# A change to a kernel

A Trainium2 kernel in raw Bass. Each change is traced through the code before it is run; then its result is given, and at the end why.

## The inputs

From the reference program:

~~~python
kernel_name = 'mk_adaln_ffn_d1_seqx_r4_7d5846'
~~~

The reference program's inputs, by name, type and shape:

~~~text
x: float32 [64, 64, 1024]
cond_128: float32 [64, 128]
L0_cond_W0: float32 [128, 128]
L0_cond_b0: float32 [128]
L0_cond_W1: float32 [128, 128]
L0_cond_b1: float32 [128]
L0_cond_W2: float32 [128, 8]
L0_cond_b2: float32 [8]
L0_cond_weight: float32 [8, 64, 64, 1]
L0_cond_bias_k: float32 [8, 64]
L0_ffn_weight: float32 [1024, 1024]
L0_ffn_bias: float32 [1024]
L0_ffn_lora_A: float32 [3, 16, 1024]
L0_ffn_lora_B: float32 [3, 1024, 16]
L0_ffn_lora_start_indices: int32 [4]
~~~

## The kernel

This version passes the check below.

~~~python
from contextlib import ExitStack
import concourse.bass as bass
from concourse import mybir
BATCH = 64
CHAN = 64
HID = 1024
EMB = 128
NMIX = 8
NLORA = 3
RANK = 16
P = 128
NPAIR = P // CHAN
TILES = BATCH // NPAIR
KC = HID // P
HALF = 512
NH = HID // HALF
LR = NLORA * RANK
LOW = 64
SLOTS = 4
GROUP = 2
GROWS = GROUP * P
BANK_KC = HALF // P
NBANK = KC // BANK_KC
REP = P // NMIX
OG = CHAN // REP
COND_PARTS = {"cond": BATCH, "w0": P, "w1": P, "w2": NMIX, "b0": 1, "b1": 1}
DOWN_CHUNK = 1
FIRST_DOWN_CHUNK = 5
def adaln_ffn(nc, x, cond_pack, b2, mixw, bias_k, w_t, ffn_bias, lora_a_t, lora_b_t, starts, out):
    F32 = mybir.dt.float32
    F32R = mybir.dt.float32r
    I32 = mybir.dt.int32
    ALU = mybir.AluOpType
    ACT = mybir.ActivationFunctionType
    AX_X = mybir.AxisListType.X
    agg_b_dram = nc.dram_tensor("agg_b_scratch", [BATCH, CHAN], F32, kind="Internal").ap()
    ctx = ExitStack()
    with ctx:
        def sb(name, shape, dt=F32):
            return ctx.enter_context(nc.sbuf_tensor(name, shape, dt))
        def ps(name, shape):
            return ctx.enter_context(nc.psum_tensor(name, shape, F32))
        def sem(name):
            return ctx.enter_context(nc.semaphore(name))
        w_hi = sb("w_hi", [P, KC, HID], F32R)
        w_lo = sb("w_lo", [P, KC, HID], F32R)
        w_stage = sb("w_stage", [P, SLOTS, HID])
        x_tile = sb("x_tile", [P, SLOTS, HID])
        u_hi = sb("u_hi", [P, SLOTS // GROUP, KC, GROWS], F32R)
        u_lo = sb("u_lo", [P, SLOTS // GROUP, KC, GROWS], F32R)
        u_sum = sb("u_sum", [P, NBANK, BANK_KC, P])
        out_tile = sb("out_tile", [P, 2, HID])
        mix_blk = sb("mix_blk", [P, TILES, P])
        agg_b_all = sb("agg_b_all", [P, BATCH * CHAN])
        a_stage = sb("a_stage", [P, KC, LR])
        a_parts = sb("a_parts", [P, KC, P], F32R)
        b_stage = sb("b_stage", [P, HID])
        b_hi = sb("b_hi", [P, HID], F32R)
        b_lo = sb("b_lo", [P, HID], F32R)
        t_low_a = sb("t_low_a", [LR, GROWS])
        t_sum = sb("t_sum", [LR, GROWS])
        t_masked = sb("t_masked", [LR, GROWS])
        t_parts = sb("t_parts", [P, 2, GROWS], F32R)
        cond_all = sb("cond_all", [P, sum(COND_PARTS.values())])
        cond_part, at = {}, 0
        for name, width in COND_PARTS.items():
            cond_part[name] = cond_all[:, at:at + width]
            at += width
        warm = sb("warm", [P, 1])
        b2_sb = sb("b2_sb", [BATCH, NMIX])
        h1 = sb("h1", [P, BATCH])
        h2 = sb("h2", [P, BATCH])
        logits = sb("logits", [BATCH, NMIX])
        top = sb("top", [BATCH, 1])
        neg_top = sb("neg_top", [BATCH, 1])
        expd = sb("expd", [BATCH, NMIX])
        exp_sum = sb("exp_sum", [BATCH, 1])
        exp_inv = sb("exp_inv", [BATCH, 1])
        att_rep = sb("att_rep", [BATCH, REP, NMIX])
        att_diag = sb("att_diag", [P, REP, BATCH])
        diag = sb("diag", [P, REP])
        ident = sb("ident", [BATCH, BATCH])
        mixw_sb = sb("mixw_sb", [P, OG, 2, CHAN])
        bias_k_sb = sb("bias_k_sb", [NMIX, CHAN])
        agg_b_sb = sb("agg_b_sb", [BATCH, CHAN])
        starts_i = sb("starts_i", [LR, 2], I32)
        starts_f = sb("starts_f", [LR, 2])
        batch_i = sb("batch_i", [LR, BATCH], I32)
        batch_f = sb("batch_f", [LR, BATCH])
        want = sb("want", [LR, 2])
        mask_a = sb("mask_a", [LR, BATCH])
        mask_b = sb("mask_b", [LR, BATCH])
        mask = sb("mask", [LR, BATCH])
        out_ps = [[ps(f"out_ps{i}{h}", [P, HALF]) for h in range(NH)] for i in range(2)]
        mix_ps = [ps(f"mix_ps{h}", [P, BANK_KC, P]) for h in range(NBANK)]
        t_ps = ps("t_ps", [P, GROWS])
        cond_ps = ps("cond_ps", [P, HALF])
        setup_ps = [out_ps[0][0], out_ps[0][1], out_ps[1][0], out_ps[1][1]]
        x_in = [sem(f"x_in{s}") for s in range(SLOTS)]
        w_in = [sem(f"w_in{s}") for s in range(SLOTS)]
        cond_in = sem("cond_in")
        b2_in = sem("b2_in")
        warm_ready = sem("warm_ready")
        warmed = sem("warmed")
        mixw_in = sem("mixw_in")
        bias_k_in = sem("bias_k_in")
        starts_in = sem("starts_in")
        a_in = sem("a_in")
        b_in = sem("b_in")
        consts_begun = sem("consts_begun")
        diag_made = sem("diag_made")
        ident_made = sem("ident_made")
        want_made = sem("want_made")
        b_cleared = sem("b_cleared")
        h1_summed = sem("h1_summed")
        h1_ready = sem("h1_ready")
        h2_summed = sem("h2_summed")
        h2_ready = sem("h2_ready")
        logits_summed = sem("logits_summed")
        logits_ready = sem("logits_ready")
        top_ready = sem("top_ready")
        exp_ready = sem("exp_ready")
        soft = sem("soft")
        att_ready = sem("att_ready")
        att_t_summed = sem("att_t_summed")
        diag_ready = sem("diag_ready")
        agg_b_summed = sem("agg_b_summed")
        agg_b_ready = sem("agg_b_ready")
        agg_b_out = sem("agg_b_out")
        agg_b_in = [sem(f"agg_b_in{n}") for n in range(2)]
        mixw_summed = sem("mixw_summed")
        mixw_used = sem("mixw_used")
        blk_cleared = sem("blk_cleared")
        blk_even = sem("blk_even")
        blk_odd = sem("blk_odd")
        starts_ready = sem("starts_ready")
        mask_parts = sem("mask_parts")
        mask_ready = sem("mask_ready")
        parts_cleared = sem("parts_cleared")
        w_hi_ready = sem("w_hi_ready")
        w_lo_ready = sem("w_lo_ready")
        a_hi_ready = sem("a_hi_ready")
        a_lo_ready = sem("a_lo_ready")
        b_hi_ready = sem("b_hi_ready")
        b_lo_ready = sem("b_lo_ready")
        mix_done = sem("mix_done")
        u_summed = sem("u_summed")
        u_hi_ready = sem("u_hi_ready")
        u_lo_ready = sem("u_lo_ready")
        t_done = sem("t_done")
        t_low_copied = sem("t_low_copied")
        t_summed = sem("t_summed")
        t_masked_ready = sem("t_masked_ready")
        t_hi_ready = sem("t_hi_ready")
        t_lo_ready = sem("t_lo_ready")
        tile_done = sem("tile_done")
        tile_added = sem("tile_added")
        stored = [sem(f"stored{i}") for i in range(2)]
        block = ctx.enter_context(nc.Block())
        def all_steps(engine, step):
            for s in range(SLOTS):
                step(s, s)
            with engine.Fori(1, TILES // SLOTS - 1) as turn:
                for s in range(SLOTS):
                    step(turn * SLOTS + s, s)
            for s in range(SLOTS):
                step(TILES - SLOTS + s, s)
        def is_first(j, count):
            return isinstance(j, int) and j < count
        def has_next(j):
            return not isinstance(j, int) or j + GROUP < TILES
        @block.sync
        def _(sp):
            sp.dma_start(cond_all[:], cond_pack).then_inc(cond_in, 16)
            sp.dma_start(b2_sb[:], b2.to_broadcast([BATCH, NMIX])).then_inc(b2_in, 16)
            sp.dma_start(bias_k_sb[:], bias_k).then_inc(bias_k_in, 16)
            for half in range(2):
                sp.dma_start(mixw_sb[:, :, half, :], mixw).then_inc(mixw_in, 16)
            def load_w(c):
                if c >= SLOTS:
                    sp.wait_ge(w_hi_ready, c - SLOTS + 1)
                    sp.wait_ge(w_lo_ready, c - SLOTS + 1)
                sp.dma_start(w_stage[:, c % SLOTS, :], w_t[c]).then_inc(w_in[c % SLOTS], 16)
            for c in range(SLOTS):
                load_w(c)
            for s in range(GROUP):
                sp.dma_start(x_tile[:, s, :], x[s]).then_inc(x_in[s], 16)
            def spread_agg_b(n, lo, hi):
                sp.dma_start(agg_b_all[:, lo * CHAN:hi * CHAN],
                             agg_b_dram[lo:hi, :].rearrange("(a b) c -> a (b c)", a=1)
                             .to_broadcast([P, (hi - lo) * CHAN])).then_inc(agg_b_in[n], 16)
            sp.wait_ge(agg_b_ready, 1)
            sp.dma_start(agg_b_dram, agg_b_sb[:]).then_inc(agg_b_out, 16)
            sp.wait_ge(agg_b_out, 16)
            spread_agg_b(0, 0, SLOTS * NPAIR)
            for s in range(GROUP, SLOTS):
                sp.dma_start(x_tile[:, s, :], x[s]).then_inc(x_in[s], 16)
            for c in range(SLOTS, KC):
                load_w(c)
            spread_agg_b(1, SLOTS * NPAIR, BATCH)
            def step(j, s):
                sp.wait_ge(tile_added, j + 1)
                sp.dma_start(out[j], out_tile[:, s % 2, :]).then_inc(stored[s % 2], 16)
                if not isinstance(j, int) or j + SLOTS < TILES:
                    sp.dma_start(x_tile[:, s, :], x[j + SLOTS]).then_inc(x_in[s], 16)
            all_steps(sp, step)
            for i in range(2):
                sp.wait_ge(stored[i], 16 * TILES // 2)
        @block.gpsimd
        def _(pool):
            pool.memset(diag[:], 1.0).then_inc(consts_begun, 1)
            pool.wait_ge(consts_begun, 1)
            pool.affine_select(out=diag[:], in_=diag[:], compare_op=ALU.is_ge, fill=0.0, base=0,
                               pattern=[[-NMIX, REP]], channel_multiplier=1).then_inc(consts_begun, 1)
            pool.wait_ge(consts_begun, 2)
            pool.affine_select(out=diag[:], in_=diag[:], compare_op=ALU.is_ge, fill=0.0, base=NMIX - 1,
                               pattern=[[NMIX, REP]], channel_multiplier=-1).then_inc(diag_made, 1)
            pool.memset(ident[:], 0.0).then_inc(consts_begun, 1)
            pool.wait_ge(consts_begun, 3)
            pool.affine_select(out=ident[:], in_=ident[:], compare_op=ALU.not_equal, fill=1.0, base=0,
                               pattern=[[-1, BATCH]], channel_multiplier=1).then_inc(ident_made, 1)
            pool.memset(b_stage[:], 0.0).then_inc(b_cleared, 1)
            pool.dma_start(starts_i[:, 0:1], starts[2:3, :].to_broadcast([LR, 1])).then_inc(starts_in, 16)
            pool.dma_start(starts_i[0:RANK, 1:2], starts[1:2, :].to_broadcast([RANK, 1])).then_inc(starts_in, 16)
            pool.dma_start(starts_i[RANK:LR, 1:2], starts[3:4, :].to_broadcast([LR - RANK, 1])).then_inc(starts_in, 16)
            pool.dma_start(a_stage[:], lora_a_t).then_inc(a_in, 16)
            pool.wait_ge(b_cleared, 1)
            pool.dma_start(b_stage[0:LR, :], lora_b_t).then_inc(b_in, 16)
            pool.dma_start(b_stage[LR:LR + 1, :], ffn_bias).then_inc(b_in, 16)
            pool.dma_start(b_stage[LOW:LOW + LR, :], lora_b_t).then_inc(b_in, 16)
            pool.memset(a_parts[:].bitcast(F32), 0.0).then_inc(parts_cleared, 1)
            pool.wait_ge(parts_cleared, 1)
            pool.memset(t_parts[32:LOW, :, :].bitcast(F32), 1.0).then_inc(parts_cleared, 1)
            pool.wait_ge(parts_cleared, 2)
            pool.memset(t_parts[P - 32:P, :, :].bitcast(F32), 0.0).then_inc(parts_cleared, 1)
            pool.wait_ge(parts_cleared, 3)
            pool.iota(batch_i[:], [[1, BATCH]], 0, 0).then_inc(want_made, 1)
            pool.memset(want[:], 1.0).then_inc(consts_begun, 1)
            pool.wait_ge(consts_begun, 4)
            pool.affine_select(out=want[:, 0:1], in_=want[:, 0:1], compare_op=ALU.is_ge, fill=0.0,
                               base=RANK - 1, pattern=[[0, 1]], channel_multiplier=-1).then_inc(want_made, 1)
            pool.affine_select(out=want[:, 1:2], in_=want[:, 1:2], compare_op=ALU.is_ge, fill=0.0,
                               base=-RANK, pattern=[[0, 1]], channel_multiplier=1).then_inc(consts_begun, 1)
            pool.wait_ge(consts_begun, 5)
            pool.affine_select(out=want[:, 1:2], in_=want[:, 1:2], compare_op=ALU.is_ge, fill=0.0,
                               base=2 * RANK - 1, pattern=[[0, 1]], channel_multiplier=-1).then_inc(want_made, 1)
        @block.scalar
        def _(act):
            act.wait_ge(warm_ready, 1)
            act.activation(warm[:, 0:1], warm[:, 0:1], ACT.Gelu).then_inc(warmed, 1)
            act.wait_ge(h1_summed, 1)
            act.activation(h1[:], cond_ps[:, 0:BATCH], ACT.Gelu, bias=cond_part["b0"]).then_inc(h1_ready, 1)
            act.wait_ge(h2_summed, 1)
            act.activation(h2[:], cond_ps[:, BATCH:2 * BATCH], ACT.Gelu, bias=cond_part["b1"]).then_inc(h2_ready, 1)
            act.wait_ge(warmed, 1)
            act.activation(warm[:, 0:1], warm[:, 0:1], ACT.Exp).then_inc(warmed, 1)
            act.wait_ge(top_ready, 1)
            act.activation(expd[:], logits[:], ACT.Exp, bias=neg_top[:, 0:1],
                           accum_out=exp_sum[:, 0:1]).then_inc(exp_ready, 1)
            act.wait_ge(agg_b_summed, 1)
            act.activation(agg_b_sb[:], cond_ps[0:BATCH, 256:256 + CHAN], ACT.Copy).then_inc(agg_b_ready, 1)
            def w_high(c):
                act.wait_ge(w_in[c % SLOTS], 16 * (c // SLOTS + 1))
                act.activation(w_hi[:, c, :], w_stage[:, c % SLOTS, :], ACT.Copy).then_inc(w_hi_ready, 1)
            def blk_odd_part(n):
                act.wait_ge(mixw_summed, n + 1)
                q, h = n // 2, n % 2
                lo = CHAN + q * REP + h * REP // 2
                act.activation(mix_blk[CHAN:P, :, lo:lo + REP // 2].rearrange("p t o -> p o t"),
                               setup_ps[n % 4][CHAN:P, :].rearrange("p (o t b) -> p o t b", b=2, t=TILES)[:, :, :, 1],
                               ACT.Copy).then_inc(blk_odd, 1)
            act.wait_ge(blk_cleared, 2)
            for n in range(2 * OG):
                blk_odd_part(n)
                if n in (2, 5):
                    w_high(n // 3)
            def u_high(j, s):
                for h in range(NBANK):
                    act.wait_ge(u_summed, NBANK * j + h + 1)
                    act.activation(u_hi[:, s // GROUP, h * BANK_KC:(h + 1) * BANK_KC, (s % GROUP) * P:(s % GROUP + 1) * P],
                                   u_sum[:, h, :, :], ACT.Copy).then_inc(u_hi_ready, 1)
            w_high(2)
            u_high(0, 0)
            w_high(3)
            u_high(1, 1)
            act.wait_ge(parts_cleared, 3)
            act.wait_ge(a_in, 16)
            act.activation(a_parts[:, :, 0:LR], a_stage[:], ACT.Copy).then_inc(a_hi_ready, 1)
            for c in range(SLOTS, KC):
                w_high(c)
            act.wait_ge(b_in, 48)
            act.activation(b_hi[:], b_stage[:], ACT.Copy).then_inc(b_hi_ready, 1)
            def step(j, s):
                if s % GROUP == 0:
                    g = j // GROUP
                    act.wait_ge(t_done, g + 1)
                    act.activation(t_low_a[:], t_ps[LOW:LOW + LR, :], ACT.Copy).then_inc(t_low_copied, 1)
                    act.wait_ge(t_masked_ready, g + 1)
                    act.activation(t_parts[0:LR, s // GROUP, :], t_masked[:], ACT.Copy).then_inc(t_hi_ready, 1)
                if has_next(j):
                    u_high(j + GROUP, (s + GROUP) % SLOTS)
            all_steps(act, step)
        @block.vector
        def _(dve):
            dve.memset(warm[:], 0.0).then_inc(warm_ready, 1)
            dve.memset(mix_blk[0:CHAN, :, CHAN:P], 0.0).then_inc(blk_cleared, 1)
            dve.memset(mix_blk[CHAN:P, :, 0:CHAN], 0.0).then_inc(blk_cleared, 1)
            def w_low(c):
                dve.wait_ge(w_hi_ready, c + 1)
                dve.tensor_tensor(w_lo[:, c, :], w_stage[:, c % SLOTS, :], w_hi[:, c, :].bitcast(F32),
                                  ALU.subtract).then_inc(w_lo_ready, 1)
            dve.wait_ge(logits_summed, 1)
            dve.wait_ge(b2_in, 16)
            dve.tensor_tensor(logits[:], cond_ps[0:BATCH, 128:128 + NMIX], b2_sb[:], ALU.add).then_inc(logits_ready, 1)
            dve.wait_ge(logits_ready, 1)
            dve.reduce_max(top[:], logits[:], AX_X).then_inc(soft, 1)
            dve.wait_ge(soft, 1)
            dve.tensor_scalar(neg_top[:], top[:], -1.0, None, ALU.mult).then_inc(top_ready, 1)
            dve.wait_ge(exp_ready, 1)
            dve.reciprocal(exp_inv[:], exp_sum[:]).then_inc(soft, 1)
            dve.wait_ge(soft, 2)
            dve.tensor_scalar(att_rep[:], expd[:].unsqueeze(1).to_broadcast([BATCH, REP, NMIX]),
                              exp_inv[:, 0:1], None, ALU.mult).then_inc(att_ready, 1)
            dve.wait_ge(att_t_summed, 1)
            dve.wait_ge(diag_made, 1)
            for h in range(2):
                groups = slice(h * REP // 2, (h + 1) * REP // 2)
                dve.tensor_tensor(att_diag[:, groups, :],
                                  cond_ps[:, 192:192 + BATCH].unsqueeze(1).to_broadcast([P, REP // 2, BATCH]),
                                  diag[:, groups].unsqueeze(2).to_broadcast([P, REP // 2, BATCH]),
                                  ALU.mult).then_inc(diag_ready, 1)
            for n in range(2 * OG):
                dve.wait_ge(mixw_summed, n + 1)
                q, h = n // 2, n % 2
                lo = q * REP + h * REP // 2
                dve.tensor_copy(mix_blk[0:CHAN, :, lo:lo + REP // 2].rearrange("p t o -> p o t"),
                                setup_ps[n % 4][0:CHAN, :].rearrange("p (o t b) -> p o t b", b=2, t=TILES)[:, :, :, 0]).then_inc(blk_even, 1)
                if n in (2, 5):
                    w_low(n // 3)
            def u_sums(j, s):
                for h in range(NBANK):
                    dve.wait_ge(mix_done, NBANK * j + h + 1)
                    if not is_first(j, 1):
                        dve.wait_ge(u_lo_ready, NBANK * (j - 1) + h + 1)
                    rows = agg_b_all[:, bass.ts(j, P)].unsqueeze(1).to_broadcast([P, BANK_KC, P])
                    dve.tensor_tensor(u_sum[:, h, :, :], mix_ps[h][:], rows, ALU.add).then_inc(u_summed, 1)
            def u_lows(j, s):
                for h in range(NBANK):
                    dve.wait_ge(u_hi_ready, NBANK * j + h + 1)
                    part = (slice(None), s // GROUP, slice(h * BANK_KC, (h + 1) * BANK_KC),
                            slice((s % GROUP) * P, (s % GROUP + 1) * P))
                    dve.tensor_tensor(u_lo[part], u_sum[:, h, :, :], u_hi[part].bitcast(F32),
                                      ALU.subtract).then_inc(u_lo_ready, 1)
            w_low(2)
            dve.wait_ge(agg_b_in[0], 16)
            u_sums(0, 0)
            u_lows(0, 0)
            w_low(3)
            u_sums(1, 1)
            u_lows(1, 1)
            dve.wait_ge(a_hi_ready, 1)
            dve.tensor_tensor(a_parts[:, :, LOW:LOW + LR], a_stage[:], a_parts[:, :, 0:LR].bitcast(F32),
                              ALU.subtract).then_inc(a_lo_ready, 1)
            for c in range(SLOTS, KC):
                w_low(c)
            dve.wait_ge(want_made, 3)
            dve.wait_ge(starts_in, 48)
            dve.tensor_copy(starts_f[:], starts_i[:]).then_inc(starts_ready, 1)
            dve.tensor_copy(batch_f[:], batch_i[:]).then_inc(starts_ready, 1)
            dve.wait_ge(starts_ready, 2)
            dve.tensor_scalar(mask_a[:], batch_f[:], starts_f[:, 0:1], want[:, 0:1], ALU.is_lt, ALU.is_equal).then_inc(mask_parts, 1)
            dve.tensor_scalar(mask_b[:], batch_f[:], starts_f[:, 1:2], want[:, 1:2], ALU.is_lt, ALU.is_equal).then_inc(mask_parts, 1)
            dve.wait_ge(mask_parts, 2)
            dve.tensor_tensor(mask[:], mask_a[:], mask_b[:], ALU.mult).then_inc(mask_ready, 1)
            dve.wait_ge(b_hi_ready, 1)
            dve.tensor_tensor(b_lo[:], b_stage[:], b_hi[:].bitcast(F32), ALU.subtract).then_inc(b_lo_ready, 1)
            def add_x(j, s):
                dve.wait_ge(tile_done, j + 1)
                if not is_first(j, 2):
                    dve.wait_ge(stored[s % 2], (j // 2) * 16 if isinstance(j, int) else (j - s % 2) * 8)
                for h in range(NH):
                    cols = slice(h * HALF, (h + 1) * HALF)
                    last = dve.tensor_tensor(out_tile[:, s % 2, cols], out_ps[s % 2][h][:], x_tile[:, s, cols], ALU.add)
                last.then_inc(tile_added, 1)
            def step(j, s):
                if not is_first(j, 1):
                    add_x(j - 1, (s - 1) % SLOTS)
                if s % GROUP == 0:
                    g = j // GROUP
                    dve.wait_ge(t_low_copied, g + 1)
                    if not is_first(j, 1):
                        dve.wait_ge(t_masked_ready, g)
                        dve.wait_ge(t_lo_ready, g)
                    dve.tensor_tensor(t_sum[:], t_ps[0:LR, :], t_low_a[:], ALU.add).then_inc(t_summed, 1)
                    dve.wait_ge(t_summed, g + 1)
                    own = mask[:, bass.ts(j // GROUP, GROUP * NPAIR)].unsqueeze(2).to_broadcast([LR, GROUP * NPAIR, CHAN])
                    dve.tensor_tensor(t_masked[:].rearrange("p (b c) -> p b c", c=CHAN),
                                      t_sum[:].rearrange("p (b c) -> p b c", c=CHAN), own,
                                      ALU.mult).then_inc(t_masked_ready, 1)
                    dve.wait_ge(t_hi_ready, g + 1)
                    dve.tensor_tensor(t_parts[LOW:LOW + LR, s // GROUP, :], t_masked[:],
                                      t_parts[0:LR, s // GROUP, :].bitcast(F32), ALU.subtract).then_inc(t_lo_ready, 1)
                if has_next(j):
                    if is_first(j, 3) and j == SLOTS - GROUP:
                        dve.wait_ge(agg_b_in[1], 16)
                    u_sums(j + GROUP, (s + GROUP) % SLOTS)
                    u_lows(j + GROUP, (s + GROUP) % SLOTS)
            all_steps(dve, step)
            add_x(TILES - 1, SLOTS - 1)
        @block.tensor
        def _(pe):
            pe.wait_ge(cond_in, 16)
            pe.matmul(cond_ps[:, 0:BATCH], cond_part["w0"], cond_part["cond"], start=True, stop=True).then_inc(h1_summed, 1)
            pe.wait_ge(h1_ready, 1)
            pe.matmul(cond_ps[:, BATCH:2 * BATCH], cond_part["w1"], h1[:], start=True, stop=True).then_inc(h2_summed, 1)
            pe.wait_ge(h2_ready, 1)
            pe.matmul(cond_ps[0:BATCH, 128:128 + NMIX], h2[:], cond_part["w2"], start=True, stop=True).then_inc(logits_summed, 1)
            pe.wait_ge(ident_made, 1)
            pe.wait_ge(att_ready, 1)
            pe.matmul(cond_ps[:, 192:192 + BATCH], att_rep[:].rearrange("b g k -> b (g k)"), ident[:],
                      start=True, stop=True).then_inc(att_t_summed, 1)
            pe.wait_ge(mixw_in, 32)
            for n in range(2 * OG):
                q, h = n // 2, n % 2
                if n < 2:
                    pe.wait_ge(diag_ready, h + 1)
                if n == 1:
                    pe.wait_ge(bias_k_in, 16)
                    pe.matmul(cond_ps[0:BATCH, 256:256 + CHAN], att_diag[0:NMIX, 0, :], bias_k_sb[:],
                              start=True, stop=True).then_inc(agg_b_summed, 1)
                if n >= 4:
                    pe.wait_ge(blk_even, n - 3)
                    pe.wait_ge(blk_odd, n - 3)
                pe.matmul(setup_ps[n % 4][:], mixw_sb[:, q, :, :].rearrange("p a i -> p (a i)"),
                          att_diag[:, h * REP // 2:(h + 1) * REP // 2, :].rearrange("p g b -> p (g b)"),
                          start=True, stop=True).then_inc(mixw_summed, 1)
            def mix_chunk(j, s, c):
                h, k = c // BANK_KC, c % BANK_KC
                if k == 0:
                    if c == 0:
                        if isinstance(j, int):
                            pe.wait_ge(x_in[s], 16 * (j // SLOTS + 1))
                        else:
                            pe.wait_ge(x_in[s], (j - s + SLOTS) * (16 // SLOTS))
                    if not is_first(j, 1):
                        pe.wait_ge(u_summed, NBANK * (j - 1) + h + 1)
                mm = pe.matmul(mix_ps[h][:, k, :], x_tile[:, s, c * P:(c + 1) * P], mix_blk[:, j, :],
                               start=True, stop=True)
                if k == BANK_KC - 1:
                    mm.then_inc(mix_done, 1)
            pe.wait_ge(blk_even, 2 * OG)
            pe.wait_ge(blk_odd, 2 * OG)
            for j in range(GROUP):
                for c in range(KC):
                    mix_chunk(j, j, c)
            def main_chunk(s, c, first_tile):
                lhs = (slice(None), s // GROUP, c, slice((s % GROUP) * P, (s % GROUP + 1) * P))
                if first_tile:
                    pe.wait_ge(w_hi_ready, c + 1)
                    pe.wait_ge(w_lo_ready, c + 1)
                for u_part, w_part in ((u_hi, w_hi), (u_hi, w_lo), (u_lo, w_hi)):
                    for h in range(NH):
                        pe.matmul(out_ps[s % 2][h][:], u_part[lhs], w_part[:, c, h * HALF:(h + 1) * HALF],
                                  start=(c == 0 and u_part is u_hi and w_part is w_hi), stop=False)
            def lora_down(g, parity):
                if not isinstance(g, int) or g > 0:
                    pe.wait_ge(t_summed, g)
                else:
                    pe.wait_ge(a_hi_ready, 1)
                    pe.wait_ge(a_lo_ready, 1)
                pe.wait_ge(u_lo_ready, NBANK * GROUP * (g + 1))
                for c in range(KC):
                    for u_part in (u_hi, u_lo):
                        mm = pe.matmul(t_ps[:], a_parts[:, c, :], u_part[:, parity, c, :],
                                       start=(c == 0 and u_part is u_hi), stop=(c == KC - 1 and u_part is u_lo))
                mm.then_inc(t_done, 1)
            def lora_up(j, s, first_tile):
                if first_tile:
                    pe.wait_ge(b_hi_ready, 1)
                    pe.wait_ge(b_lo_ready, 1)
                if s % GROUP == 0:
                    pe.wait_ge(t_hi_ready, j // GROUP + 1)
                    pe.wait_ge(t_lo_ready, j // GROUP + 1)
                lhs = t_parts[:, s // GROUP, (s % GROUP) * P:(s % GROUP + 1) * P]
                for part in (b_hi, b_lo):
                    for h in range(NH):
                        mm = pe.matmul(out_ps[s % 2][h][:], lhs, part[:, h * HALF:(h + 1) * HALF],
                                       start=False, stop=part is b_lo)
                mm.then_inc(tile_done, 1)
            def step(j, s):
                first_tile = is_first(j, 1)
                pe.wait_ge(u_lo_ready, NBANK * (j + 1))
                if not is_first(j, 2):
                    pe.wait_ge(tile_added, j - 1)
                for c in range(KC):
                    main_chunk(s, c, first_tile)
                    if c == (FIRST_DOWN_CHUNK if first_tile else DOWN_CHUNK) and s % GROUP == 0:
                        lora_down(j // GROUP, s // GROUP)
                    if c < KC // 2 and has_next(j):
                        for m in range(2):
                            mix_chunk(j + GROUP, (s + GROUP) % SLOTS, 2 * c + m)
                lora_up(j, s, first_tile)
            all_steps(pe, step)
def kernel(**inputs):
    import numpy as np
    import concourse.bacc as bacc
    from concourse.bass_utils import run_bass_kernel_spmd
    def layout(a, shape, axes):
        return np.ascontiguousarray(np.transpose(np.reshape(a, shape), axes))
    i = {name: np.asarray(a) for name, a in inputs.items()}
    arrays = {
        "x": i["x"].reshape(TILES, P, HID),
        "cond_pack": np.concatenate([
            np.transpose(i["cond_128"]), i["L0_cond_W0"], i["L0_cond_W1"], i["L0_cond_W2"],
            i["L0_cond_b0"].reshape(P, 1), i["L0_cond_b1"].reshape(P, 1)], axis=1),
        "b2": i["L0_cond_b2"].reshape(1, NMIX),
        "mixw": layout(i["L0_cond_weight"], (NMIX, OG, REP, CHAN), (2, 0, 1, 3)).reshape(P, OG, CHAN),
        "bias_k": i["L0_cond_bias_k"],
        "w_t": layout(i["L0_ffn_weight"], (HID, KC, P), (1, 2, 0)),
        "ffn_bias": i["L0_ffn_bias"].reshape(1, HID),
        "lora_a_t": layout(i["L0_ffn_lora_A"], (LR, KC, P), (2, 1, 0)),
        "lora_b_t": layout(i["L0_ffn_lora_B"], (NLORA, HID, RANK), (0, 2, 1)).reshape(LR, HID),
        "starts": i["L0_ffn_lora_start_indices"].reshape(NLORA + 1, 1),
    }
    arrays = {name: np.ascontiguousarray(a) for name, a in arrays.items()}
    nc = bacc.Bacc("TRN2", target_bir_lowering=False, num_devices=1)
    args = {name: nc.dram_tensor(f"in_{name}", a.shape, mybir.dt.from_np(a.dtype), kind="ExternalInput").ap()
            for name, a in arrays.items()}
    out = nc.dram_tensor("out", (TILES, P, HID), mybir.dt.float32, kind="ExternalOutput").ap()
    adaln_ffn(nc, out=out, **args)
    r = run_bass_kernel_spmd(nc, [{f"in_{name}": a for name, a in arrays.items()}], core_ids=[0])
    return r.results[0]["out"].reshape(BATCH, CHAN, HID)
~~~

## The check

Each version is built for the chip and then run in the instruction-level simulator with its race detector on. The run must end, and the outputs must be finite and agree with the reference within bounds. A version can fail by a data race, a semaphore race, a deadlock, NaN or inf, wrong values, a read of memory that it has not written, or a refusal by the build. The simulator fills memory that was never written with NaN and refuses most reads of bytes that still belong to an earlier tile. The race detector takes semaphore waits and drains, with what follows from them, as order. Queue order serves between TensorE's matmuls and transposes, except in the row-tile case below; on another engine it does not order a compute instruction's write after an earlier compute instruction's read, whatever the distance. It also counts as data races, when nothing orders them, two engines on one PSUM bank and 32-partition quadrant, reads included; two matmuls from different row tiles of one tiling mode into one bank and quadrant; and two Pool instructions in which different Q7 cores both read or both write the same 16 partitions, the cores being counted from each operand's start partition. A wait on an engine's compute instruction covers its earlier compute instructions. Most reads of SBUF or PSUM bytes last written under another tensor's name are refused, padding included.

## Change 1, to the kernel above

~~~diff
--- before.py
+++ after.py
@@ -22,7 +22,8 @@
 BANK_KC = HALF // P
 NBANK = KC // BANK_KC
 REP = P // NMIX
-OG = CHAN // REP
+OSET = REP // NPAIR
+OG = CHAN // OSET
 COND_PARTS = {"cond": BATCH, "w0": P, "w1": P, "w2": NMIX, "b0": 1, "b1": 1}
 DOWN_CHUNK = 1
 FIRST_DOWN_CHUNK = 5
@@ -77,10 +78,11 @@
         exp_sum = sb("exp_sum", [BATCH, 1])
         exp_inv = sb("exp_inv", [BATCH, 1])
         att_rep = sb("att_rep", [BATCH, REP, NMIX])
-        att_diag = sb("att_diag", [P, REP, BATCH])
+        att_t = sb("att_t", [NMIX, BATCH])
+        att_diag = sb("att_diag", [P, OSET, TILES])
         diag = sb("diag", [P, REP])
         ident = sb("ident", [BATCH, BATCH])
-        mixw_sb = sb("mixw_sb", [P, OG, 2, CHAN])
+        mixw_sb = sb("mixw_sb", [P, OG, NPAIR, CHAN])
         bias_k_sb = sb("bias_k_sb", [NMIX, CHAN])
         agg_b_sb = sb("agg_b_sb", [BATCH, CHAN])
         starts_i = sb("starts_i", [LR, 2], I32)
@@ -102,6 +104,7 @@
         b2_in = sem("b2_in")
         warm_ready = sem("warm_ready")
         warmed = sem("warmed")
+        mixw_cleared = sem("mixw_cleared")
         mixw_in = sem("mixw_in")
         bias_k_in = sem("bias_k_in")
         starts_in = sem("starts_in")
@@ -123,13 +126,13 @@
         soft = sem("soft")
         att_ready = sem("att_ready")
         att_t_summed = sem("att_t_summed")
+        att_t_ready = sem("att_t_ready")
         diag_ready = sem("diag_ready")
         agg_b_summed = sem("agg_b_summed")
         agg_b_ready = sem("agg_b_ready")
         agg_b_out = sem("agg_b_out")
         agg_b_in = [sem(f"agg_b_in{n}") for n in range(2)]
         mixw_summed = sem("mixw_summed")
-        mixw_used = sem("mixw_used")
         blk_cleared = sem("blk_cleared")
         blk_even = sem("blk_even")
         blk_odd = sem("blk_odd")
@@ -174,17 +177,18 @@
             sp.dma_start(cond_all[:], cond_pack).then_inc(cond_in, 16)
             sp.dma_start(b2_sb[:], b2.to_broadcast([BATCH, NMIX])).then_inc(b2_in, 16)
             sp.dma_start(bias_k_sb[:], bias_k).then_inc(bias_k_in, 16)
-            for half in range(2):
-                sp.dma_start(mixw_sb[:, :, half, :], mixw).then_inc(mixw_in, 16)
+            sp.wait_ge(mixw_cleared, 1)
+            for b in range(NPAIR):
+                sp.dma_start(mixw_sb[b * CHAN:(b + 1) * CHAN, :, b, :], mixw).then_inc(mixw_in, 16)
             def load_w(c):
                 if c >= SLOTS:
                     sp.wait_ge(w_hi_ready, c - SLOTS + 1)
                     sp.wait_ge(w_lo_ready, c - SLOTS + 1)
                 sp.dma_start(w_stage[:, c % SLOTS, :], w_t[c]).then_inc(w_in[c % SLOTS], 16)
-            for c in range(SLOTS):
-                load_w(c)
             for s in range(GROUP):
                 sp.dma_start(x_tile[:, s, :], x[s]).then_inc(x_in[s], 16)
+                load_w(s)
+            load_w(2)
             def spread_agg_b(n, lo, hi):
                 sp.dma_start(agg_b_all[:, lo * CHAN:hi * CHAN],
                              agg_b_dram[lo:hi, :].rearrange("(a b) c -> a (b c)", a=1)
@@ -193,9 +197,11 @@
             sp.dma_start(agg_b_dram, agg_b_sb[:]).then_inc(agg_b_out, 16)
             sp.wait_ge(agg_b_out, 16)
             spread_agg_b(0, 0, SLOTS * NPAIR)
+            load_w(3)
             for s in range(GROUP, SLOTS):
                 sp.dma_start(x_tile[:, s, :], x[s]).then_inc(x_in[s], 16)
-            for c in range(SLOTS, KC):
+                load_w(s + GROUP)
+            for c in range(KC - GROUP, KC):
                 load_w(c)
             spread_agg_b(1, SLOTS * NPAIR, BATCH)
             def step(j, s):
@@ -208,6 +214,8 @@
                 sp.wait_ge(stored[i], 16 * TILES // 2)
         @block.gpsimd
         def _(pool):
+            pool.memset(mixw_sb[:], 0.0).then_inc(mixw_cleared, 1)
+            pool.wait_ge(mixw_cleared, 1)
             pool.memset(diag[:], 1.0).then_inc(consts_begun, 1)
             pool.wait_ge(consts_begun, 1)
             pool.affine_select(out=diag[:], in_=diag[:], compare_op=ALU.is_ge, fill=0.0, base=0,
@@ -246,6 +254,9 @@
                                base=2 * RANK - 1, pattern=[[0, 1]], channel_multiplier=-1).then_inc(want_made, 1)
         @block.scalar
         def _(act):
+            def w_high(c):
+                act.wait_ge(w_in[c % SLOTS], 16 * (c // SLOTS + 1))
+                act.activation(w_hi[:, c, :], w_stage[:, c % SLOTS, :], ACT.Copy).then_inc(w_hi_ready, 1)
             act.wait_ge(warm_ready, 1)
             act.activation(warm[:, 0:1], warm[:, 0:1], ACT.Gelu).then_inc(warmed, 1)
             act.wait_ge(h1_summed, 1)
@@ -257,23 +268,22 @@
             act.wait_ge(top_ready, 1)
             act.activation(expd[:], logits[:], ACT.Exp, bias=neg_top[:, 0:1],
                            accum_out=exp_sum[:, 0:1]).then_inc(exp_ready, 1)
+            w_high(0)
+            act.wait_ge(diag_ready, 1)
+            act.activation(att_t[:], cond_ps[0:NMIX, 192:192 + BATCH], ACT.Copy).then_inc(att_t_ready, 1)
             act.wait_ge(agg_b_summed, 1)
             act.activation(agg_b_sb[:], cond_ps[0:BATCH, 256:256 + CHAN], ACT.Copy).then_inc(agg_b_ready, 1)
-            def w_high(c):
-                act.wait_ge(w_in[c % SLOTS], 16 * (c // SLOTS + 1))
-                act.activation(w_hi[:, c, :], w_stage[:, c % SLOTS, :], ACT.Copy).then_inc(w_hi_ready, 1)
             def blk_odd_part(n):
                 act.wait_ge(mixw_summed, n + 1)
-                q, h = n // 2, n % 2
-                lo = CHAN + q * REP + h * REP // 2
-                act.activation(mix_blk[CHAN:P, :, lo:lo + REP // 2].rearrange("p t o -> p o t"),
-                               setup_ps[n % 4][CHAN:P, :].rearrange("p (o t b) -> p o t b", b=2, t=TILES)[:, :, :, 1],
+                lo = CHAN + n * 2 * OSET
+                act.activation(mix_blk[CHAN:P, :, lo:lo + 2 * OSET].rearrange("p t o -> p o t"),
+                               setup_ps[n][CHAN:P, :].rearrange("p (o t) -> p o t", t=TILES),
                                ACT.Copy).then_inc(blk_odd, 1)
             act.wait_ge(blk_cleared, 2)
-            for n in range(2 * OG):
+            for n in range(OG // 2):
                 blk_odd_part(n)
-                if n in (2, 5):
-                    w_high(n // 3)
+                if n == 1:
+                    w_high(1)
             def u_high(j, s):
                 for h in range(NBANK):
                     act.wait_ge(u_summed, NBANK * j + h + 1)
@@ -323,20 +333,20 @@
                               exp_inv[:, 0:1], None, ALU.mult).then_inc(att_ready, 1)
             dve.wait_ge(att_t_summed, 1)
             dve.wait_ge(diag_made, 1)
-            for h in range(2):
-                groups = slice(h * REP // 2, (h + 1) * REP // 2)
-                dve.tensor_tensor(att_diag[:, groups, :],
-                                  cond_ps[:, 192:192 + BATCH].unsqueeze(1).to_broadcast([P, REP // 2, BATCH]),
-                                  diag[:, groups].unsqueeze(2).to_broadcast([P, REP // 2, BATCH]),
+            for b in range(NPAIR):
+                rows, groups = slice(b * CHAN, (b + 1) * CHAN), slice(b * OSET, (b + 1) * OSET)
+                own = cond_ps[rows, 192:192 + BATCH].rearrange("p (t b) -> p b t", b=NPAIR)[:, b, :]
+                dve.tensor_tensor(att_diag[rows, :, :], own.unsqueeze(1).to_broadcast([CHAN, OSET, TILES]),
+                                  diag[rows, groups].unsqueeze(2).to_broadcast([CHAN, OSET, TILES]),
                                   ALU.mult).then_inc(diag_ready, 1)
-            for n in range(2 * OG):
+            w_low(0)
+            for n in range(OG // 2):
                 dve.wait_ge(mixw_summed, n + 1)
-                q, h = n // 2, n % 2
-                lo = q * REP + h * REP // 2
-                dve.tensor_copy(mix_blk[0:CHAN, :, lo:lo + REP // 2].rearrange("p t o -> p o t"),
-                                setup_ps[n % 4][0:CHAN, :].rearrange("p (o t b) -> p o t b", b=2, t=TILES)[:, :, :, 0]).then_inc(blk_even, 1)
-                if n in (2, 5):
-                    w_low(n // 3)
+                lo = n * 2 * OSET
+                dve.tensor_copy(mix_blk[0:CHAN, :, lo:lo + 2 * OSET].rearrange("p t o -> p o t"),
+                                setup_ps[n][0:CHAN, :].rearrange("p (o t) -> p o t", t=TILES)).then_inc(blk_even, 1)
+                if n == 2:
+                    w_low(1)
             def u_sums(j, s):
                 for h in range(NBANK):
                     dve.wait_ge(mix_done, NBANK * j + h + 1)
@@ -419,21 +429,19 @@
             pe.wait_ge(att_ready, 1)
             pe.matmul(cond_ps[:, 192:192 + BATCH], att_rep[:].rearrange("b g k -> b (g k)"), ident[:],
                       start=True, stop=True).then_inc(att_t_summed, 1)
-            pe.wait_ge(mixw_in, 32)
-            for n in range(2 * OG):
-                q, h = n // 2, n % 2
-                if n < 2:
-                    pe.wait_ge(diag_ready, h + 1)
-                if n == 1:
+            pe.wait_ge(mixw_in, 16 * NPAIR)
+            pe.wait_ge(diag_ready, NPAIR)
+            for q in range(OG):
+                cols = slice(q % 2 * OSET * TILES, (q % 2 + 1) * OSET * TILES)
+                mm = pe.matmul(setup_ps[q // 2][:, cols], mixw_sb[:, q, :, :].rearrange("p b i -> p (b i)"),
+                               att_diag[:].rearrange("p o t -> p (o t)"), start=True, stop=True)
+                if q % 2 == 1:
+                    mm.then_inc(mixw_summed, 1)
+                if q == 1:
                     pe.wait_ge(bias_k_in, 16)
-                    pe.matmul(cond_ps[0:BATCH, 256:256 + CHAN], att_diag[0:NMIX, 0, :], bias_k_sb[:],
+                    pe.wait_ge(att_t_ready, 1)
+                    pe.matmul(cond_ps[0:BATCH, 256:256 + CHAN], att_t[:], bias_k_sb[:],
                               start=True, stop=True).then_inc(agg_b_summed, 1)
-                if n >= 4:
-                    pe.wait_ge(blk_even, n - 3)
-                    pe.wait_ge(blk_odd, n - 3)
-                pe.matmul(setup_ps[n % 4][:], mixw_sb[:, q, :, :].rearrange("p a i -> p (a i)"),
-                          att_diag[:, h * REP // 2:(h + 1) * REP // 2, :].rearrange("p g b -> p (g b)"),
-                          start=True, stop=True).then_inc(mixw_summed, 1)
             def mix_chunk(j, s, c):
                 h, k = c // BANK_KC, c % BANK_KC
                 if k == 0:
@@ -448,8 +456,8 @@
                                start=True, stop=True)
                 if k == BANK_KC - 1:
                     mm.then_inc(mix_done, 1)
-            pe.wait_ge(blk_even, 2 * OG)
-            pe.wait_ge(blk_odd, 2 * OG)
+            pe.wait_ge(blk_even, OG // 2)
+            pe.wait_ge(blk_odd, OG // 2)
             for j in range(GROUP):
                 for c in range(KC):
                     mix_chunk(j, j, c)
@@ -514,7 +522,7 @@
             np.transpose(i["cond_128"]), i["L0_cond_W0"], i["L0_cond_W1"], i["L0_cond_W2"],
             i["L0_cond_b0"].reshape(P, 1), i["L0_cond_b1"].reshape(P, 1)], axis=1),
         "b2": i["L0_cond_b2"].reshape(1, NMIX),
-        "mixw": layout(i["L0_cond_weight"], (NMIX, OG, REP, CHAN), (2, 0, 1, 3)).reshape(P, OG, CHAN),
+        "mixw": layout(i["L0_cond_weight"], (NMIX, OG, OSET, CHAN), (2, 0, 1, 3)).reshape(OSET * NMIX, OG, CHAN),
         "bias_k": i["L0_cond_bias_k"],
         "w_t": layout(i["L0_ffn_weight"], (HID, KC, P), (1, 2, 0)),
         "ffn_bias": i["L0_ffn_bias"].reshape(1, HID),
~~~

### Trace

1. Hunks in order.
- Constants: `OSET` = 16 // 2 = 8; `OG` goes from 4 to 8.
- Buffers: new `att_t` [8,64]; `att_diag` becomes [128,8,32]; `mixw_sb` becomes [128,8,2,64].
- Semaphores: `mixw_cleared` and `att_t_ready` added, the unused `mixw_used` removed.
- Sync: waits on `mixw_cleared`, two `mixw` DMAs onto partition halves; W and x loads reordered.
- Pool: memset of `mixw_sb` first.
- Scalar: `w_high(0)` earlier, new copy `cond_ps[0:NMIX, 192:256]` to `att_t` behind `diag_ready` >= 1; `blk_odd_part` runs 4 times.
- Vector: `att_diag` written per partition half; `w_low(0)` earlier; 4 even copies.
- Tensor: 8 matmuls, two per `setup_ps` bank; the bias matmul reads `att_t`; `blk_even`/`blk_odd` waits inside the loop removed; final waits are 4.
- Host: `mixw` laid out as [64,8,64].

2. `mixw_sb`. Is every byte written before the matmul reads it? `pool.memset(mixw_sb[:], 0.0).then_inc(mixw_cleared, 1)` covers the tensor; `sp.wait_ge(mixw_cleared, 1)` orders both DMAs after it. b=0 writes partitions 0-63, slot 0; b=1 writes partitions 64-127, slot 1. Each destination is [64,8,64], the shape of `mixw`. `pe.wait_ge(mixw_in, 16 * NPAIR)` is 32, the full total of both DMAs, so no partial count meets it. `pool.wait_ge(mixw_cleared, 1)` separates the memset from the next Pool instruction. SBUF: `mixw_sb` grows from 2048 to 4096 bytes, `att_t` adds 256, `att_diag` shrinks from 4096 to 1024; the net is 768 bytes less.

3. Sync loads. The order of W chunks is 0, 1, 2, then 3 after `spread_agg_b(0, ...)`, then `load_w(s + GROUP)` = 4, 5, then `range(6, 8)` = 6, 7. All eight load once. Is there a cycle? Sync blocks at `agg_b_ready` with chunks 0-2 issued. Before `agg_b_ready`, Scalar needs only `w_in[0]` >= 16 for `w_high(0)`, already issued. `load_w(4)` waits for `w_hi_ready`, `w_lo_ready` >= 1; `load_w(7)` waits for 4, which needs `w_high(3)` and `w_low(3)`. Those follow `u_high(0, 0)` and `u_lows(0, 0)`, which need `x_in[0]` and `agg_b_in[0]`, both issued earlier. `w_high` still runs in order 0, 1, 2, 3, 4-7, and `w_low` likewise, so the counts keep their meaning. Each `w_in[slot]` gets its second DMA only after the first was consumed. No cycle forms.

4. `att_diag` on Vector, bank and quadrants. `cond_ps` is [128,512] fp32, 2048 bytes a partition, one bank. After `dve.wait_ge(att_t_summed, 1)`:
- b=0: `rows` = 0:64, reads `cond_ps` quadrants 0 and 1, then `diag_ready` = 1.
- b=1: `rows` = 64:128, reads quadrants 2 and 3, then `diag_ready` = 2.
Each instruction has one PSUM input and one SBUF input, all operands starting at the same partition, 0 or 64. For p in 64-127, p // 8 lies in 8-15, which is `groups` for b=1; the diagonal selects o = p // 8 - 8. `own` picks batch 2t + b.

5. The new Scalar read of `cond_ps`. Does it collide with Vector? `act.wait_ge(diag_ready, 1)` is met first by the b=0 instruction; both increments come from one engine in order, so the count is unambiguous. The copy reads partitions 0-7, quadrant 0. The b=0 read of quadrant 0 is complete by then. The b=1 read may overlap in time, but it is in quadrants 2 and 3. The Trainium skill, page "PSUM — Partial Sum Buffer", states that two engines collide on one bank and quadrant, reads included, and that different quadrants of one bank ran clean. The earlier Vector read of `cond_ps[0:BATCH, 128:136]` is covered by the same wait, being an earlier Vector instruction. The producing matmul is ordered through `att_t_summed`, then Vector, then `diag_ready`. No later Vector instruction reads `cond_ps`. Vector reaches b=0 without needing `w_high(0)`, so the wait is satisfiable.

6. The bias matmul into `cond_ps[0:BATCH, 256:320]`, quadrants 0 and 1. Readers before it: Vector b=0 and b=1, covered by `pe.wait_ge(diag_ready, NPAIR)`; the Scalar copy, covered by `pe.wait_ge(att_t_ready, 1)`, which also orders the write of `att_t` before its first read. `att_t[k, batch]` is `att[batch, k]` for group g=0, the values that the old `att_diag[0:NMIX, 0, :]` held. Shapes: K=8, M=64, N=64, both operands at partition 0. Its K=8 tile sits between full-K matmuls that write `setup_ps`, other banks. The last TensorE write to `cond_ps` finished before `att_t_summed`. Scalar reads the result behind `agg_b_summed`.

7. The mixing matmuls. `lhsT` is [128,128], the moving operand [128,256].
- q=0: bank 0, columns 0:256; q=1: bank 0, columns 256:512, `mixw_summed` = 1.
- q=4, 5: bank 2, count 3.
- q=6, 7: bank 3, count 4.
Two `start=True` writes share a bank. The same PSUM page says such a write clears the written-bits of the bank but not its data; nothing accumulates here, so columns 0:256 survive. Only the odd matmul increments; the Trainium skill, page "TensorE: Matmul & The Clock Gate", says matmuls end in program order, and both are the same full row tile. The removed waits `blk_even`, `blk_odd` >= n - 3 guarded bank reuse; `q // 2` takes 0-3, each bank once, so there is no reuse to guard.

8. Evacuation. For n = 0-3 both engines wait on `mixw_summed` >= n + 1. Vector reads `setup_ps[n][0:CHAN]`, quadrants 0-1; Scalar reads `[CHAN:P]`, quadrants 2-3; TensorE has moved to bank n + 1 or `cond_ps`. The source is [64,16,32], the destination columns lo:lo+16: 0-63 in total for Vector, 64-127 for Scalar. The off-diagonal blocks come from the two memsets. `blk_even` and `blk_odd` each reach 4 = `OG // 2`; these waits precede the reads of `mix_blk` and the later `main_chunk` writes to `out_ps`.

9. Values. `mixw[o*8+k, q, i]` = W[k, q*8+o, i]. The output at partition b*64+i, column o*32+t, sums over partitions of half b only, because the other half of slot b is zero: the sum over k of W[k, q*8+o, i] times att[2t+b, k]. In bank n, the column group (q % 2)*8 + o maps to channel n*16 + (q % 2)*8 + o = q*8 + o. `mix_blk` receives what the earlier version built.

10. Neighbours. `w_high(0)` and `w_low(0)` touch only `w_stage`, `w_hi`, `w_lo`, ordered by `w_in[0]` and `w_hi_ready` >= 1. `x[2]`, `x[3]` still load once before the loop.

11. Forecast. No fault turned up in shapes, counts, coverage or values. The riskiest new access is the Scalar read of `cond_ps[0:NMIX, 192:192 + BATCH]` while Vector may still read that bank; `act.wait_ge(diag_ready, 1)` orders it after the only overlapping quadrant-0 read, and `pe.wait_ge(att_t_ready, 1)` orders the next write. The version should pass.

Verdict before the run: it passes the check (chance of passing: 85 in 100).

### Result

The version passed the check.

## Why change 1 passed

A near version failed with a data race:

~~~text
PsumBankConflict: PSUM bank conflict (core 0): Activation READ(cond_ps) and the earlier DVE READ(cond_ps) both use PSUM bank 7, partitions 0-31, and nothing orders them: the earlier instruction is DVE instruction #9 and engine Activation is only synchronized with DVE instructions through #8.
Prior Instruction I-393 : DVE TensorTensor wait:S[diag_made]>=1 out=[dt.float32@att_diag_set:[[256, 64], [1, 256]]] in=[dt.float32@cond_ps_set+192:[[512, 64], [0, 8], [2, 32]], dt.float32@diag_set:[[16, 64], [1, 8], [0, 32]]] op=AluOpType.mult  update:S[diag_ready]++1
[cut]
~~~

From that version to this one:

~~~diff
--- before.py
+++ after.py
@@ -270,5 +270,5 @@
                            accum_out=exp_sum[:, 0:1]).then_inc(exp_ready, 1)
             w_high(0)
-            act.wait_ge(att_t_summed, 1)
+            act.wait_ge(diag_ready, 1)
             act.activation(att_t[:], cond_ps[0:NMIX, 192:192 + BATCH], ACT.Copy).then_inc(att_t_ready, 1)
             act.wait_ge(agg_b_summed, 1)
~~~

The riskiest place is the new Scalar copy of `cond_ps[0:NMIX, 192:192 + BATCH]` into `att_t`, beside the Vector reads that build `att_diag`. The rule comes from the Trainium skill, page "PSUM — Partial Sum Buffer": two engines on one bank and 32-partition quadrant collide, even when both only read, while different quadrants of a bank may be accessed together. The near version's message agrees.

`act.wait_ge(diag_ready, 1)` keeps the copy right. The b=0 `tensor_tensor` reads partitions 0-63 and makes the first increment. The copy reads partitions 0-7 after it. The b=1 read stays in partitions 64-127.

The near version waited on `att_t_summed` instead. That orders the copy after the matmul, but releases Scalar and Vector together. The message names bank 7, partitions 0-31, and I-393, a 64-partition read at `cond_ps_set+192` with `[2, 32]`: the b=0 instruction. Counting Vector's queue (three memsets, add, `reduce_max`, negate, `reciprocal`, `att_rep`), `att_rep` is #8, the last one Scalar knew through `att_ready` and `att_t_summed`; b=0 is #9. The Activation read is likely the `att_t` copy, the one whose wait differs.

The kernel before the change had no such copy: the bias matmul took `att_diag[0:NMIX, 0, :]` from SBUF. Behaviour on the chip: not run.

The trace in hindsight. Step 5 decided it: it named the quadrant-0 overlap between the `att_t` copy and the b=0 Vector read and closed it with `act.wait_ge(diag_ready, 1)`, the one line in which the failing near version differs. No step rested on left-out lines or a guess. The result settles, for the simulator, that the unordered b=1 read in quadrants 2-3 is no conflict, that two `start=True` matmuls may share a `setup_ps` bank, that the removed `blk_even`/`blk_odd` waits were not needed, and that the index mapping of step 9 gives values within bounds.

To carry over. When a change adds a second engine's read of a PSUM tensor, a wait on the producing matmul is not enough: list the other engine's accesses to that bank by 32-partition quadrant, and check that a wait orders the new read against each one that shares a quadrant.
